# Later placement of the softmax division in the Vector engine's schedule for the attention mix

A Trainium2 kernel in raw Bass, reviewed for correctness before it was run.

## The reference

~~~python
import numpy as np
import jax
import jax.numpy as jnp
def _softmax(x, axis=-1):
    return jax.nn.softmax(x, axis=axis)
def _gelu(x):
    return jax.nn.gelu(x, approximate=True)
def _silu(x):
    return jax.nn.silu(x)
def _sigmoid(x):
    return jax.nn.sigmoid(x)
def _layernorm(x, axis=-1, eps=1e-05):
    m = jnp.mean(x, axis=axis, keepdims=True)
    v = jnp.var(x, axis=axis, keepdims=True)
    return (x - m) / jnp.sqrt(v + eps)
def _scatter_add(tgt, idx, src, axis=0):
    return tgt.at[idx].add(src)
def _segment_sum(src, seg, n):
    return jax.ops.segment_sum(src, seg, n)
kernel_name = 'mk_adaln_d1_jaxref_r4_c55e5d'
def setup_inputs(seed: int=0):
    np.random.seed(seed)
    _w = jnp.asarray
    def _L0_attn_setup():
        import jax, jax.numpy as jnp
        import numpy as np
        B, T = (4, 512)
        D_MODEL = 256
        N_HEADS = 8
        HEAD_DIM = 64
        KV_LRANK = 64
        def _orthogonalize_per_head(w):
            chunks = w.reshape(N_HEADS, HEAD_DIM, D_MODEL)
            def ns(m):
                A = m @ m.T
                Bm = 1.5 * jnp.eye(HEAD_DIM, dtype=m.dtype) - 0.5 * A
                return Bm @ m
            return jax.vmap(ns)(chunks).reshape(w.shape)
        key = jax.random.key(seed)
        ks = jax.random.split(key, 6)
        def lin(k, out_dim, in_dim):
            bound = 1.0 / np.sqrt(in_dim)
            return jax.random.uniform(k, (out_dim, in_dim), jnp.float32, -bound, bound)
        Wq = _orthogonalize_per_head(lin(ks[0], N_HEADS * HEAD_DIM, D_MODEL))
        return {'x': jax.random.normal(ks[1], (B, T, D_MODEL), jnp.float32), 'Wq': Wq, 'Wkv_down': lin(ks[2], KV_LRANK, D_MODEL), 'Wk_up': lin(ks[3], N_HEADS * HEAD_DIM, KV_LRANK), 'Wv_up': lin(ks[4], N_HEADS * HEAD_DIM, KV_LRANK), 'Wo': lin(ks[5], D_MODEL, N_HEADS * HEAD_DIM)}
    _L0_attn_in = _L0_attn_setup()
    def _L0_ffn_setup():
        import jax, jax.numpy as jnp
        import numpy as np
        R = 64
        key = jax.random.key(seed)
        k1, k2, k3 = jax.random.split(key, 3)
        B, S, D_IN, D_OUT = (8, 1024, 256, 256)
        x = jax.random.normal(k1, (B, S, D_IN), dtype=jnp.float32)
        weight = jax.random.normal(k2, (D_OUT, D_IN), dtype=jnp.float32) * (1.0 / np.sqrt(D_IN))
        disha = jax.random.normal(k3, (R, D_OUT), dtype=jnp.float32) * 0.01
        return {'x': x, 'weight': weight, 'disha': disha}
    _L0_ffn_in = _L0_ffn_setup()
    _L0_c = _w((lambda *s: np.random.randn(*s).astype(np.float32) * 0.05)(16, 256))
    _L0_wmod = _w((lambda *s: np.random.randn(*s).astype(np.float32) * 0.05)(256, 6 * 256) * 256 ** (-0.5))
    _d = {'L0_attn_x': _L0_attn_in['x'], 'L0_attn_Wq': _L0_attn_in['Wq'], 'L0_attn_Wkv_down': _L0_attn_in['Wkv_down'], 'L0_attn_Wk_up': _L0_attn_in['Wk_up'], 'L0_attn_Wv_up': _L0_attn_in['Wv_up'], 'L0_attn_Wo': _L0_attn_in['Wo'], 'L0_ffn_weight': _L0_ffn_in['weight'], 'L0_ffn_disha': _L0_ffn_in['disha'], 'L0_c': _L0_c, 'L0_wmod': _L0_wmod}
    _x0 = _d['L0_attn_x']
    _d['L0_attn_x'] = jax.random.normal(jax.random.fold_in(jax.random.key(seed), 1), (16, 1024, 256), dtype=_x0.dtype)
    del _x0
    return _d
def reference(L0_attn_x, L0_attn_Wq, L0_attn_Wkv_down, L0_attn_Wk_up, L0_attn_Wv_up, L0_attn_Wo, L0_ffn_weight, L0_ffn_disha, L0_c, L0_wmod):
    def _L0_attn_ref(x, Wq, Wkv_down, Wk_up, Wv_up, Wo):
        import jax, jax.numpy as jnp
        import numpy as np
        B, T = (4, 512)
        D_MODEL = 256
        N_HEADS = 8
        HEAD_DIM = 64
        KV_LRANK = 64
        def _orthogonalize_per_head(w):
            chunks = w.reshape(N_HEADS, HEAD_DIM, D_MODEL)
            def ns(m):
                A = m @ m.T
                Bm = 1.5 * jnp.eye(HEAD_DIM, dtype=m.dtype) - 0.5 * A
                return Bm @ m
            return jax.vmap(ns)(chunks).reshape(w.shape)
        b, t, _ = x.shape
        q = (x @ Wq.T).reshape(b, t, N_HEADS, HEAD_DIM)
        kv_latent = x @ Wkv_down.T
        k = (kv_latent @ Wk_up.T).reshape(b, t, N_HEADS, HEAD_DIM)
        v = (kv_latent @ Wv_up.T).reshape(b, t, N_HEADS, HEAD_DIM)
        scale = HEAD_DIM ** (-0.5)
        scores = jnp.einsum('bqhd,bkhd->bhqk', q, k) * scale
        attn = jax.nn.softmax(scores, axis=-1)
        out = jnp.einsum('bhqk,bkhd->bqhd', attn, v)
        out = out.reshape(b, t, N_HEADS * HEAD_DIM)
        return out @ Wo.T
    def _L0_ffn_ref(x, weight, disha):
        import jax, jax.numpy as jnp
        import numpy as np
        R = 64
        result = jnp.einsum('bsd,od->bso', x, weight)
        r = disha.shape[0]
        pooled = x.reshape(*x.shape[:-1], x.shape[-1] // r, r).sum(axis=-2)
        return result + pooled @ disha
    x = L0_attn_x
    mod = (_silu(L0_c) @ L0_wmod).reshape(L0_c.shape[0], 6, 1, -1)
    sa, ca, ga, sb, cb, gb = (mod[:, 0], mod[:, 1], mod[:, 2], mod[:, 3], mod[:, 4], mod[:, 5])
    ga = (2 * (ga >= 0) - 1) * jnp.maximum(jnp.abs(ga), 0.25)
    gb = (2 * (gb >= 0) - 1) * jnp.maximum(jnp.abs(gb), 0.25)
    h = _layernorm(x, axis=-1) * (1 + ca) + sa
    x = x + ga * _L0_attn_ref(h, L0_attn_Wq, L0_attn_Wkv_down, L0_attn_Wk_up, L0_attn_Wv_up, L0_attn_Wo)
    h = _layernorm(x, axis=-1) * (1 + cb) + sb
    x = x + gb * _L0_ffn_ref(h, L0_ffn_weight, L0_ffn_disha)
    return x
_drawn_inputs = setup_inputs
def setup_inputs(seed=0):
    import zlib
    import numpy as np
    out = dict(_drawn_inputs(seed))
    spreads = {}
    factors = {'L0_attn_Wq': 8.0,
     'L0_attn_Wkv_down': 8.0,
     'L0_attn_Wk_up': 8.0,
     'L0_attn_Wv_up': 8.0,
     'L0_attn_Wo': 8.0,
     'L0_ffn_weight': 5.997,
     'L0_ffn_disha': 37.496}
    for name, (base, spread) in spreads.items():
        noise = np.random.default_rng([zlib.crc32(name.encode()), seed]).standard_normal(out[name].shape)
        drawn = base * np.exp(spread * noise) if base else spread * noise
        out[name] = jnp.asarray(drawn.astype(out[name].dtype))
    for name, factor in factors.items():
        out[name] = (out[name] * factor).astype(out[name].dtype)
    return out
~~~

## The kernel before

This version passed the check below.

Parts that the change does not touch are left out, as marked.

~~~python
from contextlib import ExitStack
import concourse.bass as bass
from concourse import mybir
P = 128
ALU = mybir.AluOpType
ACT = mybir.ActivationFunctionType
AX_X = mybir.AxisListType.X
F32 = mybir.dt.float32
F32R = mybir.dt.float32r
B, T, D = 16, 1024, 256
H, HD, R = 8, 64, 64
PAIRS = H // 2
HALF = T // 2
NT = T // P
NF = D // P
STEPS = H * NT
SCALE = float(HD) ** -0.5
EPS = 1e-5
GATE_FLOOR = 0.25
CHUNKS = 4
CT = NT // CHUNKS
RING = 4
ADDS = NT - 1
GROUPS = STEPS // NT
SPREAD_LAG, RECIP_LAG, OUT_LAG, BACK_LAG, MIX_LAG = 1, 2, 2, 3, 4
MIXED = 2
MAX_LAG = 48
STATS_STEPS = (2, 2, 3, 4, 8, 8, 9, 9)
APPLY_STEPS = (6, 10)
GATE_STEPS = ((1, 13), (3, 16), (7, 17))
def step_of(kind, i):
    return {
        "norm_t": (10, 12, 14, 15)[i % 4],
        "latent": 15 + 2 * i,
        "values_t": 20 + 2 * i,
        "query": NT * (i + 2) + 2,
        "max_row": STEPS - 4 + NT * i,
        "denominator": NT * (i + 1) + 3,
        "mixed_hi": 18 + NT * i,
        "mixed_lo": 18 + NT * i,
        "out_proj": 24 + NT * i,
        "norm2_t": 30 + NT * i,
        "h2_split": 31 + NT * i,
        "ffn": 36 + NT * i,
    }[kind]
LAST = {
    "mixed_hi": (8, 8, 9, 10),
    "mixed_lo": (8, 8, 10, 11),
    "out_proj": (8, 9, 11, 14),
    "norm2_t": (10, 13, 16, 18),
    "h2_split": (11, 14, 16, 18),
    "ffn": (12, 15, 17, 19),
}
BANK_A = {"norm_t": (2 * NF, 1), "values_t": (2, 1), "max_row": (GROUPS, 1), "denominator": (GROUPS, 0), "norm2_t": (CHUNKS, -1)}
BANK_B = {"latent": (2, 1), "query": (2 * PAIRS, 1), "out_proj": (CHUNKS, -1), "ffn": (CHUNKS, -1)}
class Count:
    def __init__(self, i, per, base):
        self.i, self.per, self.base = i, per, base
    def __add__(self, k):
        if isinstance(k, Count):
            return Count(self.i, self.per + k.per, self.base + k.base)
        return Count(self.i, self.per, self.base + k)
    def __sub__(self, k):
        return self + -k
    def __mul__(self, k):
        return Count(self.i, self.per * k, self.base * k)
    __radd__, __rmul__ = __add__, __mul__
    def value(self):
        return self.i * self.per + self.base
def value(n):
    return n.value() if isinstance(n, Count) else n
class Slot:
    def __init__(self, c, par, has_n=True, has_c=True, has_o=True):
        self.c, self.n, self.o = c, c + 1, c - 1
        self.par = par
        self.has_n, self.has_c, self.has_o = has_n, has_c, has_o
        self.lists = [self._pieces(x) for x in (BANK_A, BANK_B)]
    def _batch(self, which):
        return {1: (self.n, self.has_n), 0: (self.c, self.has_c), -1: (self.o, self.has_o)}[which]
    def step(self, kind, i):
        if kind in LAST and not self.has_c:
            return LAST[kind][i]
        return step_of(kind, i)
    def _pieces(self, bank):
        found = []
        for rank, (kind, (count, which)) in enumerate(bank.items()):
            for i in range(count):
                s = self.step(kind, i)
                w = which
                if s >= STEPS:
                    s, w = s - STEPS, which - 1
                batch, there = self._batch(w)
                if there:
                    found.append((s, rank, kind, i, w))
        return sorted(found)
    def at(self, s):
        return [(kind, i, bank, self._batch(w)[0], w) for bank, pieces in enumerate(self.lists)
                for (t, _, kind, i, w) in pieces if t == s]
    def before(self, bank):
        if isinstance(self.c, int):
            return sum(len(flagged(c).lists[bank]) for c in range(-1, self.c))
        return (self.c - 1) * len(self.lists[bank]) + flagged(1).before(bank)
    def through(self, bank, kind, i):
        names = [(k, j) for (_, _, k, j, _) in self.lists[bank]]
        return self.before(bank) + names.index((kind, i))
    def max_bank(self, m, ps_max, ps_scores):
        return ps_scores if not self.has_c and self.has_n and m % 2 else ps_max
    def max_item(self, s):
        if s >= MAX_LAG:
            return (self.n, s - MAX_LAG) if self.has_n else None
        return (self.c, STEPS - MAX_LAG + s) if self.has_c else None
def flagged(c):
    return Slot(c, c % 2, has_n=c + 1 < B, has_c=0 <= c < B, has_o=c > 0)
def first(z):
    return isinstance(z.n, int) and z.n == 0
def run_slots(eng, body):
    for c in range(-1, B + 1):
        body(flagged(c))
def need(eng, sem, count):
    if isinstance(count, Count):
        assert count.base > 0, "a wait inside the loop is against zero at first"
    if isinstance(count, Count) or count > 0:
        eng.wait_ge(sem, value(count))
# ... lines 124 to 126 left out
def adaln_block(nc, x, wq, wkv_down, wk_up, wv_up, wo, weight, disha, c, wmod, out):
    gates_dram = nc.dram_tensor("gates_scratch", [B, 2 * D], F32, kind="Internal").ap()
    recip_dram = nc.dram_tensor("recip_scratch", [2, T], F32, kind="Internal").ap()
    with ExitStack() as ctx:
        def sb(name, shape, dt=F32):
            return ctx.enter_context(nc.sbuf_tensor(name, shape, dt))
        def psum(name, shape):
            return ctx.enter_context(nc.psum_tensor(name, shape, F32))
        def sem(name):
            return ctx.enter_context(nc.semaphore(name))
# ... lines 137 to 170 left out
        query_m = sb("query_m", [P, 2, T], F32R)
        neg_max = sb("neg_max", [P, STEPS])
        max_row = [sb(f"max_row{i}", [NT, P], F32R) for i in range(2)]
        probs = sb("probs", [P, RING, T])
# ... lines 175 to 278 left out
        def _(sp):
# ... lines 280 to 294 left out
            def slot(z):
                for s in range(STEPS):
                    if s == 0 and z.has_n:
                        if not first(z):
                            need_alone(sp, a_full, z.before(0))
                            sp.dma_start(x_in[:, :, :], x_v[value(z.n)]).then_inc(x_loaded, 16)
                        else:
                            sp.wait_ge(gate_steps, 3 + CHUNKS)
                            for g in range(CHUNKS):
# ... lines 304 to 314 left out
                    if z.has_n and s == step_of("latent", 1) + 2:
                        need_alone(sp, b_drained, z.through(1, "latent", 1) + 1)
                        sp.dma_start(key_lo[1 - z.par][P - 1:P, :].bitcast(F32), ones_row[:, :].bitcast(F32)).then_inc(key_row_set, 16)
                    for j in range(GROUPS):
                        copy, row = STEPS + NT * (j - 1) + 1, step_of("max_row", j) + 1
                        late = row >= STEPS
                        b, there = (z.c, z.has_c) if late else (z.n, z.has_n)
                        if s == copy % STEPS and there:
                            need_alone(sp, scores_ready, 2 * NT * (GROUPS * b + j - 1))
                            if j == 0:
# ... lines 325 to 329 left out
                            sp.dma_start(query_m[:, j % 2, :].rearrange("p (h n) -> p h n", h=2).bitcast(F32),
                                         group_queries(j).bitcast(F32)).then_inc(query_m_copied, 16)
                        if s == row % STEPS and there:
                            need_alone(sp, a_drained, z.through(0, "max_row", j) + 1)
                            need_alone(sp, query_m_copied, 16 * (GROUPS * b + j + 1))
                            need_alone(sp, max_row_set, 16 * (GROUPS * b + j))
                            sp.dma_start(query_m[P - 1:P, j % 2, :].bitcast(F32),
                                         max_row[j % 2][:, :].bitcast(F32)).then_inc(max_row_set, 16)
                    for kind, i, bank, b, w in z.at(s - SPREAD_LAG):
                        if kind == "denominator":
                            need_alone(sp, a_drained, z.through(bank, kind, i) + 1)
                            need_alone(sp, recips_done, GROUPS * b + i)
                            for j in range(2):
                                sp.dma_start(denoms[j * R:(j + 1) * R, :], prob_total[j * R:j * R + 1, :]).then_inc(denoms_spread, 16)
                    for kind, i, bank, b, w in z.at(s - OUT_LAG):
                        if kind == "denominator":
                            need_alone(sp, recips_done, GROUPS * b + i + 1)
                            need_alone(sp, recips_back, 32 * (GROUPS * b + i - 1))
                            sp.dma_start(recip_dram[i % 2:i % 2 + 1, :], denoms_r[:, :]).then_inc(recips_out, 16)
                    for kind, i, bank, b, w in z.at(s - BACK_LAG):
                        if kind == "denominator":
                            need_alone(sp, recips_out, 16 * (GROUPS * b + i + 1))
# ... lines 352 to 362 left out
        def _(pe):
# ... lines 364 to 389 left out
            for h in range(H):
                rows = slice((h % 2) * HD, (h % 2) * HD + HD)
                bank = fold_out[2 * (h % 2) + h // 4]
                p = h // 2
                nc.tensor.matmul(bank[(h % 2) * R:(h % 2) * R + R, (p % 2) * D:(p % 2 + 1) * D],
                                 s_wv[rows, p, :], s_wo_t[rows, p, :], start=True, stop=True)
            for k in range(NF):
# ... lines 397 to 414 left out
            def mix(z, s):
                g, k = divmod(s, NT)
                par = z.par
                if k == 0:
                    need(pe, group_mixed, GROUPS * z.c + g - 1)
                for j in range(2):
                    last = nc.tensor.matmul(ps_mix[g % 2][j * R:j * R + R, :], values[par][:, k, :],
                                     probs[:, s % RING, j * HALF:(j + 1) * HALF],
                                     start=(k == 0), stop=(k == NT - 1))
                if k == NT - 1:
                    last.then_inc(group_done, 1)
            def scores(z, s):
                g, k = divmod(s, NT)
                if z.has_c:
                    if k == 0:
                        need(pe, max_row_set, 16 * (GROUPS * z.c + g + 1))
                    if s == 0:
                        need(pe, key_row_set, 16 * (z.c + 1))
                        if isinstance(z.c, int) and z.c == 0:
                            pe.wait_ge(maxima_done, STEPS - MAX_LAG)
                    for j in range(2):
                        need(pe, exps_done, 2 * (STEPS * z.c + s) - 1 + j)
                        nc.tensor.matmul(ps_score[j], key_hi[z.par][:, k * P:(k + 1) * P],
                                         group_queries(g)[:, j, :], start=True, stop=False)
                        nc.tensor.matmul(ps_score[j], key_lo[z.par][:, k * P:(k + 1) * P],
                                         query_m[:, g % 2, j * HALF:(j + 1) * HALF],
                                         start=False, stop=True).then_inc(scores_ready, 1)
            def maximum(z, s):
                item = z.max_item(s)
                if item:
                    b, m = item
                    gm, unit = divmod(m, NT)
                    hm, qt = 2 * (gm // 2) + unit // 4, 4 * (gm % 2) + unit % 4
                    kpar = (1 - z.par) if s >= MAX_LAG else z.par
                    if m % (2 * NT) == 0:
                        made = ("query", gm + 1)
                        here = made in [p[2:4] for p in z.lists[1] if (p[4] == 0) == (s < MAX_LAG)]
                        need(pe, b_drained, z.through(1, *made) + 1 if here else z.before(1))
                    need(pe, maxima_done, STEPS * b + m - (0 if z.has_c else 1))
                    bank = z.max_bank(m, ps_max, ps_scores)
                    for half in range(2):
                        last = nc.tensor.matmul(bank[:, half * HALF:(half + 1) * HALF],
                                                query[:, hm, qt * P:(qt + 1) * P],
                                                key_hi[kpar][:, half * HALF:(half + 1) * HALF],
                                                start=True, stop=True)
                    last.then_inc(max_scores_ready, 1)
            def side_work(z, s, denominators):
                for kind, i, bank, b, w in z.at(s):
                    if (kind == "denominator") != denominators:
                        continue
                    count = z.through(bank, kind, i)
                    side = ps_side[bank]
                    if kind == "norm_t":
                        half, f = divmod(i, NF)
# ... lines 469 to 492 left out
                    elif kind == "max_row":
                        need(pe, maxima_done, STEPS * b + NT * (i + 1))
                        need(pe, a_drained, count)
                        last = nc.tensor.transpose(side[0:NT, 0:P], neg_max[:, NT * i:NT * (i + 1)], ident[:, :])
# ... lines 497 to 521 left out
                    elif kind == "ffn":
# ... lines 523 to 528 left out
                        for j in range(CT):
                            for q, (hp, wp, f) in enumerate(products):
                                last = nc.tensor.matmul(side[:, j * D:(j + 1) * D], hp[:, f, j * P:(j + 1) * P],
                                                        wp[:, f, :], start=(q == 0), stop=(q == len(products) - 1))
                    last.then_inc(full[bank], 1)
            def mixes(z, s):
                if s == 1 and z.has_o:
                    if not z.has_c:
                        need(pe, exps_done, 2 * STEPS * z.c)
                    zo = Slot(z.o, 1 - z.par)
                    for t in range(STEPS - MIXED, STEPS):
                        mix(zo, t)
                if s > 1 and z.has_c and s % MIXED == 1:
# ... lines 542 to 545 left out
            def slot(z):
                for s in range(STEPS):
                    scores(z, s)
                    maximum(z, s)
# ... lines 550 to 553 left out
            def values_drained(z):
                before = flagged(z.c - 1) if isinstance(z.c, int) else Slot(z.c - 1, 1 - z.par)
                if not isinstance(z.c, int):
                    names = [(kind, i) for (_, _, kind, i, _) in before.lists[0]]
# ... lines 558 to 561 left out
        def _(act):
            act.wait_ge(c_loaded, 32)
            nc.scalar.activation(s_silu[:, 0, :, :], s_c, ACT.Exp, scale=-1.0).then_inc(exp_c_made, 1)
            def split_h2(z, g):
                need(act, a_drained, z.through(0, "norm2_t", g) + 1)
                need(act, b_full, z.through(1, "ffn", g - 1) + 1 if g else z.before(1))
                nc.scalar.activation(h2_hi[:, :, :], h2_t[:, :, :], ACT.Copy).then_inc(h2_hi_done, 1)
            act.wait_ge(fold_a_kept, 8)
            nc.scalar.activation(w_in_hi[:, :, :], s_w_in, ACT.Copy).then_inc(w_hi_done, 1)
            def slot(z):
                for s in range(STEPS):
                    if z.has_c:
                        old = s - RING
                        go, ko = divmod(old, NT)
                        need(act, adds_done, ADDS * (GROUPS * z.c + go) + max(ko, 1))
                        for half in range(2):
                            need(act, scores_ready, 2 * (STEPS * z.c + s) + half + 1)
                            nc.scalar.activation(probs[:, s % RING, half * HALF:(half + 1) * HALF], ps_score[half],
                                                 ACT.Exp, scale=SCALE).then_inc(exps_done, 1)
# ... lines 581 to 587 left out
                    for g in range(CHUNKS):
                        if z.has_o and s == z.step("mixed_hi", g):
                            if g == 0:
                                need(act, group_mixed, GROUPS * (z.o + 1))
                            old = g - 1 if z.has_c else g - 2
                            need(act, b_full, z.through(1, "out_proj", old) + 1 if old >= 0 else z.before(1))
                            nc.scalar.activation(mixed_parts(z, g)[0], mixed[1 - z.par][:, :, g * CT * P:(g + 1) * CT * P],
                                                 ACT.Copy).then_inc(mixed_hi_done, 1)
                    for kind, i, bank, b, w in z.at(s):
                        count = z.through(bank, kind, i)
                        if kind == "query":
                            need(act, b_full, count + 1)
# ... lines 600 to 603 left out
                        elif kind == "latent":
                            need(act, b_full, count + 1)
                            cols = slice(i * HALF, (i + 1) * HALF)
                            nc.scalar.activation(key_hi[1 - z.par][:, cols], ps_b[:, :], ACT.Copy).then_inc(key_hi_done, 1)
                            nc.scalar.activation(latent_t[:, cols], ps_b[:, :], ACT.Copy).then_inc(key_hi_done, 1)
                        elif kind == "norm_t":
# ... lines 610 to 618 left out
                        elif kind == "values_t":
                            need(act, a_full, count + 1)
                            nc.scalar.activation(values[1 - z.par][:, 4 * i:4 * i + 4, :],
                                                 ps_a[:, :].rearrange("p (t n) -> p t n", t=4)[:, :, 0:R],
                                                 ACT.Copy).then_inc(a_drained, 1)
# ... lines 624 to 643 left out
        def _(pool):
# ... lines 645 to 658 left out
            def add_probs(z, s):
# ... lines 660 to 663 left out
                total = prob_sum[g % 2]
                need(pool, exps_done, 2 * (STEPS * z.c + s + 1))
                if k > 1:
                    need(pool, adds_done, done)
                before = probs[:, (s - 1) % RING, :] if k == 1 else total[:, :]
                nc.gpsimd.tensor_tensor(out=total[:, :], in0=before, in1=probs[:, s % RING, :], op=ALU.add).then_inc(adds_done, 1)
            def slot(z):
                for s in range(STEPS):
                    if s == 0 and z.has_o:
                        add_probs(Slot(z.o, 1 - z.par), STEPS - 1)
                    if s > 0 and z.has_c:
                        add_probs(z, s - 1)
                    if s == 0:
                        if z.has_o:
                            need(pool, a_drained, z.before(0))
                            nc.gpsimd.tensor_copy(mod2[:, :], mod_cols[:, bass.ds(value(z.o), 1), 4:8].rearrange("p b k -> p (b k)")).then_inc(mod2_set, 1)
                    if s in APPLY_STEPS and z.has_n:
                        half = APPLY_STEPS.index(s)
                        tiles = slice(half * NT // 2, (half + 1) * NT // 2)
                        need_alone(pool, stats1_steps, 2 * NT * z.n + NT * (half + 1))
                        inverse_root(moments1[:, tiles, :], rstd1[:, :, tiles], rstd1_steps, 3 * (2 * z.n + half))
                        for t in range(NT)[tiles]:
                            nc.gpsimd.tensor_scalar(x_in[:, t, :], x_in[:, t, :], rstd1[:, 2, t:t + 1], rstd1[:, 1, t:t + 1],
                                                    ALU.add, ALU.mult).then_inc(x_normed, 1)
                    if s == APPLY_STEPS[-1] and z.has_n:
                        need(pool, a_drained, z.before(0))
                        if first(z):
                            pool.wait_ge(fold_b_kept, 10)
                        nc.gpsimd.tensor_copy(mod1[:, :], mod_cols[:, bass.ds(value(z.n), 1), 0:4].rearrange("p b k -> p (b k)")).then_inc(mod1_set, 1)
                    if s == GATE_STEPS[0][z.has_c] and z.has_o:
                        need(pool, gates_loaded, 16 * (z.o + 1))
                        need(pool, b_full, z.before(1))
                        nc.gpsimd.tensor_tensor(out=w_out_gated[:, :, :], in0=w_out[:, :, :],
                                                in1=gates[:, 0:1, :].broadcast_to([P, PAIRS, D]), op=ALU.mult).then_inc(gated, 1)
                        nc.gpsimd.tensor_tensor(out=w_ffn_gated[:, :, :], in0=w_ffn[:, :, :],
                                                in1=gates[:, 1:2, :].broadcast_to([P, NF, D]), op=ALU.mult).then_inc(gated, 1)
                    for g in range(CHUNKS):
                        if z.has_o and s == z.step("out_proj", g) + 2:
                            need_alone(pool, stats2_steps, 2 * (NT * z.o + CT * (g + 1)))
                            inverse_root(moments2[g % 2], rstd2[g % 2], rstd2_steps, 3 * (CHUNKS * z.o + g))
                            for j in range(CT):
                                nc.gpsimd.tensor_scalar(normed2(z, g)[:, j, :], x_mid[g][:, j, :], rstd2[g % 2][:, 2, j:j + 1],
                                                        rstd2[g % 2][:, 1, j:j + 1], ALU.add, ALU.mult).then_inc(x_normed2, 1)
            run_slots(pool, slot)
        @block.vector
        def _(dve):
            def statistics(n, t):
                if t == 0:
                    need(dve, x_loaded, 16 * (n + 1))
                nc.vector.bn_stats(stats1[:, t, :], x_in[:, t, :]).then_inc(stats1_steps, 1)
                need_alone(dve, stats1_steps, 2 * (NT * n + t) + 1)
                nc.vector.bn_aggr(moments1[:, t, :], stats1[:, t, :]).then_inc(stats1_steps, 1)
            dve.wait_ge(exp_c_made, 1)
            nc.vector.tensor_scalar(s_silu[:, 1, :, :], s_silu[:, 0, :, :], 1.0, None, ALU.add).then_inc(silu_steps, 1)
            dve.wait_ge(silu_steps, 1)
            nc.vector.reciprocal(s_silu[:, 0, :, :], s_silu[:, 1, :, :]).then_inc(silu_steps, 1)
            dve.wait_ge(silu_steps, 2)
            nc.vector.tensor_tensor(s_silu[:, 2, :, :], s_silu[:, 0, :, :], s_c, ALU.mult).then_inc(silu_steps, 1)
            for t in range(NT):
                statistics(0, t)
            dve.wait_ge(fold_a, 1)
            fold_out = [ps_score[0], ps_score[1], ps_mix[0], ps_mix[1]]
            for f in range(NF):
                for j in range(2):
                    nc.vector.tensor_copy(w_query[:, f, :].rearrange("p (k j n) -> p k j n", k=PAIRS, j=2)[:, :, j, :],
                                          fold_out[2 * f + j][:, 0:PAIRS * R].rearrange("p (k n) -> p k n", k=PAIRS)).then_inc(fold_a_kept, 1)
            for k in range(NF):
                nc.vector.tensor_copy(s_wo_t[:, :, k * P:(k + 1) * P],
                                      ps_max[:, k * HALF:(k + 1) * HALF].rearrange("p (q n) -> p q n", q=PAIRS)).then_inc(fold_a_kept, 1)
            for j in range(2):
                nc.vector.tensor_copy(w_latent[:, :, j * R:(j + 1) * R],
                                      ps_a[:, 0:NF * R].rearrange("p (f n) -> p f n", f=NF)).then_inc(fold_a_kept, 1)
            dve.wait_ge(fold_a, 2)
            sign, size = s_gate[0], s_gate[1]
            raw = ps_b[0:B, :].rearrange("p (j n) -> p j n", j=2)
            nc.vector.tensor_scalar(sign, raw, 0.0, 2.0, ALU.is_ge, ALU.mult).then_inc(fold_a_kept, 1)
            dve.wait_ge(fold_a_kept, 9)
            nc.vector.tensor_scalar(sign, sign, -1.0, None, ALU.add).then_inc(gate_steps, 1)
            dve.wait_ge(gate_steps, 1)
            nc.vector.tensor_tensor(size, raw, sign, ALU.mult).then_inc(gate_steps, 1)
            dve.wait_ge(gate_steps, 2)
            nc.vector.tensor_scalar(size, size, GATE_FLOOR, None, ALU.max).then_inc(gate_steps, 1)
            dve.wait_ge(gate_steps, 3)
            for g in range(CHUNKS):
                j, cols = g // 2, slice(g % 2 * P, (g % 2 + 1) * P)
                nc.vector.tensor_tensor(s_gate[g][:, j, cols], size[:, j, cols], sign[:, j, cols], ALU.mult).then_inc(gate_steps, 1)
            dve.wait_ge(fold_b, 1)
            for j in range(2):
                for k in range(2):
                    nc.vector.tensor_copy(w_out[j * R:(j + 1) * R, 2 * k:2 * k + 2, :],
                                          fold_out[2 * j + k][j * R:(j + 1) * R, :].rearrange("p (q n) -> p q n", q=2)).then_inc(fold_b_kept, 1)
            for k in range(NF):
                nc.vector.tensor_tensor(w_ffn[:, k, :], ps_max[:, k * HALF:k * HALF + D], s_disha, ALU.add).then_inc(fold_b_kept, 1)
            cols = ps_a[:, 0:8 * B].rearrange("p (j b) -> p b j", b=B)
            for j in range(2):
                nc.vector.tensor_scalar(mod_cols[:, :, 4 * j:4 * j + 4], cols[:, :, 4 * j:4 * j + 4], 0.0, None, ALU.add).then_inc(fold_b_kept, 1)
            dve.wait_ge(fold_b_kept, 8)
            for j in range(2):
                nc.vector.tensor_scalar(mod_cols[:, :, 4 * j:4 * j + 2], mod_cols[:, :, 4 * j:4 * j + 2], 1.0, None, ALU.add).then_inc(fold_b_kept, 1)
            def divide(z, s):
                for kind, i, bank, b, w in z.at(s - RECIP_LAG):
                    if kind == "denominator":
                        need(dve, denoms_spread, 32 * (GROUPS * b + i + 1))
                        need(dve, recips_out, 16 * (GROUPS * b + i))
                        nc.vector.reciprocal(denoms_r[:, :], denoms[:, :]).then_inc(recips_done, 1)
                for kind, i, bank, b, w in z.at(s - MIX_LAG):
                    if kind == "denominator":
                        need(dve, recips_back, 32 * (GROUPS * b + i + 1))
                        need(dve, group_done, GROUPS * b + i + 1)
                        mpar = z.par if w == 0 else 1 - z.par
                        p, half = divmod(i, 2)
                        nc.vector.tensor_tensor(mixed[mpar][:, p, half * HALF:(half + 1) * HALF], ps_mix[i % 2][:, :],
                                                recip[:, :], ALU.mult).then_inc(group_mixed, 1)
            dve.wait_ge(w_hi_done, 1)
            nc.vector.tensor_tensor(w_in_lo[:, :, :], s_w_in, w_in_hi[:, :, :].bitcast(F32), ALU.subtract).then_inc(w_split, 1)
            def slot(z):
                for s in range(STEPS):
                    item = z.max_item(s)
                    if item:
                        b, m = item
                        need(dve, max_scores_ready, STEPS * b + m + 1)
                        nc.vector.tensor_reduce(neg_max[:, m:m + 1], z.max_bank(m, ps_max, ps_scores)[:, :], AX_X, ALU.max, negate=True).then_inc(maxima_done, 1)
                    divide(z, s)
                    if s == GATE_STEPS[2][z.has_c] and z.has_o:
                        need(dve, w_out_hi_done, z.o + 1)
                        nc.vector.tensor_tensor(w_out_lo[:, :, :], w_out_gated[:, :, :], w_out_hi[:, :, :].bitcast(F32),
                                                ALU.subtract).then_inc(w_out_split, 1)
                        need(dve, w_ffn_hi_done, z.o + 1)
                        nc.vector.tensor_tensor(w_ffn_lo[:, :, :], w_ffn_gated, w_ffn_hi[:, :, :].bitcast(F32),
                                                ALU.subtract).then_inc(w_ffn_split, 1)
                    for g in range(CHUNKS):
                        if z.has_o and s == z.step("mixed_lo", g):
                            need(dve, mixed_hi_done, CHUNKS * z.o + g + 1)
                            hi, lo = mixed_parts(z, g)
                            nc.vector.tensor_tensor(lo, mixed[1 - z.par][:, :, g * CT * P:(g + 1) * CT * P],
                                                    hi.bitcast(F32), ALU.subtract).then_inc(mixed_split, 1)
                    for kind, i, bank, b, w in z.at(s - 1):
                        if kind == "norm_t":
                            need(dve, h_hi_done, 2 * NF * b + i + 1)
                            need(dve, a_drained, z.through(bank, kind, i) + 1)
                            half, f = divmod(i, NF)
                            cols = slice(half * HALF, (half + 1) * HALF)
                            nc.vector.tensor_tensor(h_lo[:, f, cols], h_whole[:, i % 2, :], h_hi[:, f, cols].bitcast(F32),
                                                    ALU.subtract).then_inc(h_split, 1)
                    for t in range(NT):
                        if z.has_n and not first(z) and s == STATS_STEPS[t]:
                            statistics(z.n, t)
                    for g in range(CHUNKS):
                        if z.has_o and s == z.step("h2_split", g):
                            need(dve, h2_hi_done, CHUNKS * z.o + g + 1)
                            nc.vector.tensor_tensor(h2_lo[:, :, :], h2_t[:, :, :], h2_hi[:, :, :].bitcast(F32),
                                                    ALU.subtract).then_inc(h2_split, 1)
                    for kind, i, bank, b, w in z.at(s):
                        if bank == 0:
                            continue
                        count = z.through(bank, kind, i)
                        if kind == "query":
                            need(dve, query_hi_done, 4 * PAIRS * b + 2 * (i + 1))
                            p, half = divmod(i, 2)
                            cols = slice(half * HALF, (half + 1) * HALF)
                            for j in range(2):
                                last = nc.vector.tensor_tensor(query[R:P, 2 * p + j, cols], ps_b[j * R:(j + 1) * R, :],
                                                               query[0:R, 2 * p + j, cols].bitcast(F32), ALU.subtract)
                            last.then_inc(b_drained, 1)
                        elif kind == "latent":
                            need(dve, key_hi_done, 4 * b + 2 * (i + 1))
                            cols = slice(i * HALF, (i + 1) * HALF)
                            nc.vector.tensor_tensor(key_lo[1 - z.par][:, cols], ps_b[:, :],
                                                    key_hi[1 - z.par][:, cols].bitcast(F32), ALU.subtract).then_inc(b_drained, 1)
                        elif kind == "out_proj":
                            need(dve, b_full, count + 1)
                            need(dve, x_mid_loaded[i], 16 * (b + 1))
                            nc.vector.tensor_tensor(x_mid[i][:, :, :], ps_b[:, :].rearrange("p (j d) -> p j d", j=CT),
                                                    x_mid[i][:, :, :], ALU.add).then_inc(b_drained, 1)
                            need(dve, b_drained, count + 1)
                            for j in range(CT):
                                nc.vector.bn_stats(stats2[i % 2][:, j, :], x_mid[i][:, j, :]).then_inc(stats2_steps, 1)
                            need_alone(dve, stats2_steps, 2 * (NT * b + CT * i) + CT)
                            for j in range(CT):
                                nc.vector.bn_aggr(moments2[i % 2][:, j, :], stats2[i % 2][:, j, :]).then_inc(stats2_steps, 1)
                        elif kind == "ffn":
                            need(dve, b_full, count + 1)
                            nc.vector.tensor_tensor(x_mid[i][:, :, :], ps_b[:, :].rearrange("p (j d) -> p j d", j=CT),
                                                    x_mid[i][:, :, :], ALU.add).then_inc(b_drained, 1)
            run_slots(dve, slot)
_INS = ['L0_attn_x', 'L0_attn_Wq', 'L0_attn_Wkv_down', 'L0_attn_Wk_up', 'L0_attn_Wv_up', 'L0_attn_Wo',
        'L0_ffn_weight', 'L0_ffn_disha', 'L0_c', 'L0_wmod']
_OUTS = [((B, T, D), 'float32')]
def kernel(**inputs):
    import numpy as _np
    import concourse.bacc as _bacc
    from concourse import mybir as _mybir
    from concourse.bass_utils import run_bass_kernel_spmd as _run
    nc = _bacc.Bacc("TRN2", target_bir_lowering=False, num_devices=1)
    arrays, args = {}, []
    for name in _INS:
        a = _np.ascontiguousarray(inputs[name])
        arrays[f"in_{name}_dram"] = a
        args.append(nc.dram_tensor(f"in_{name}_dram", a.shape, _mybir.dt.from_np(a.dtype), kind="ExternalInput").ap())
    for i, (shape, dtype) in enumerate(_OUTS):
        dt = _mybir.dt.from_np(_np.dtype(dtype))
        args.append(nc.dram_tensor(f"out_{i}_dram", shape, dt, kind="ExternalOutput").ap())
    adaln_block(nc, *args)
    r = _run(nc, [arrays], core_ids=[0])
    got = tuple(r.results[0][f"out_{i}_dram"] for i in range(len(_OUTS)))
    return got[0]
~~~

## The change

The change moves the step at which the Vector engine multiplies each finished group's mix in PSUM by its reciprocal denominators. `MIX_LAG` goes from 4 to 6, so the DRAM round trip of the reciprocals has two more steps to finish before the in-order Vector queue has to wait on it. Group 6's division now falls past the end of its batch's slot. The lookup therefore wraps: for `s < MIX_LAG` it takes the previous slot `flagged(z.c - 1)`, and that slot's parity selects the `mixed` buffer.

~~~diff
--- before.py
+++ after.py
@@ -21,9 +21,9 @@
 CT = NT // CHUNKS
 RING = 4
 ADDS = NT - 1
 GROUPS = STEPS // NT
-SPREAD_LAG, RECIP_LAG, OUT_LAG, BACK_LAG, MIX_LAG = 1, 2, 2, 3, 4
+SPREAD_LAG, RECIP_LAG, OUT_LAG, BACK_LAG, MIX_LAG = 1, 2, 2, 3, 6
 MIXED = 2
 MAX_LAG = 48
 STATS_STEPS = (2, 2, 3, 4, 8, 8, 9, 9)
 APPLY_STEPS = (6, 10)
@@ -765,13 +765,14 @@
                     if kind == "denominator":
                         need(dve, denoms_spread, 32 * (GROUPS * b + i + 1))
                         need(dve, recips_out, 16 * (GROUPS * b + i))
                         nc.vector.reciprocal(denoms_r[:, :], denoms[:, :]).then_inc(recips_done, 1)
-                for kind, i, bank, b, w in z.at(s - MIX_LAG):
+                zb = z if s >= MIX_LAG else flagged(z.c - 1)
+                for kind, i, bank, b, w in zb.at((s - MIX_LAG) % STEPS):
                     if kind == "denominator":
                         need(dve, recips_back, 32 * (GROUPS * b + i + 1))
                         need(dve, group_done, GROUPS * b + i + 1)
-                        mpar = z.par if w == 0 else 1 - z.par
+                        mpar = zb.par if w == 0 else 1 - zb.par
                         p, half = divmod(i, 2)
                         nc.vector.tensor_tensor(mixed[mpar][:, p, half * HALF:(half + 1) * HALF], ps_mix[i % 2][:, :],
                                                 recip[:, :], ALU.mult).then_inc(group_mixed, 1)
             dve.wait_ge(w_hi_done, 1)
~~~

## The check

The check is the build for the chip, then a run in the instruction-level simulator with its race detector on. The run must end, and the outputs must be finite and agree with the reference within bounds. The ways it can end:

A. it passes
B. a data race: two accesses to the same memory (SBUF, PSUM or DRAM) that nothing orders, a PSUM bank conflict among them
C. a semaphore race: a wait that different increments can meet, or an increment or clear that is not ordered with a wait and can change what the wait sees
D. deadlock or hang: instructions wait on each other for ever, whether the build finds the cycle, the simulator stops, or the run times out
E. NaN or inf turns up in an output or on the way
F. wrong values: finite, but they differ from the reference by more than the check allows
G. a read of memory that was never written or still holds another tile's data, or an access out of bounds
H. the build refuses the kernel: no space, an operand or instruction that the hardware rules do not allow, or a check of the builder such as low-precision accumulation
I. the chip stops the program with an error

## The review, before the run

**Where the division now lands.** NT = 8 and STEPS = 64. Denominator `i` sits at `NT * (i + 1) + 3`: steps 11, 19, …, 59 for i = 0..6, and 67 for i = 7, which wraps to step 3 of the next slot. With lag 4 the divisions ran at 15, 23, …, 63, and at step 7 of the next slot. With lag 6 they run at 17, 25, …, 57, then step 1 of the next slot (i = 6) and step 9 of the next slot (i = 7).

**Wrapped lookup.** Safe.
- At slot c, s = 1, `(1 - 6) % 64` = 59, so `flagged(c - 1)` yields i = 6 with w = 0 and b = c-1. `mpar = zb.par` is that batch's parity.
- At s = 9, `zb` is `z`, w = -1 and `1 - zb.par` is right.
- `flagged(-2)` and `flagged(-1)` have neither `has_c` nor `has_o`, so they yield no denominators.
- Slot 16 reaches `flagged(15)`, so group 6 of batch 15 is not lost. Each batch still gives 8 increments of `group_mixed`, 128 in all.

**`ps_mix` reuse.** Safe.
- The Tensor engine starts group g behind `need(pe, group_mixed, GROUPS * z.c + g - 1)`. The visible s == 1 case mixes t = 62 and 63, which suggests a start near step 8g+3.
- Group g-2 is divided at 8g+1, still earlier.
- The read waits on `group_done`, so bank access is ordered both ways.

**`recip` reuse.** The next group's reciprocal runs at 8(i+2)+5 on the Vector engine, after the division at 8(i+2)+1. The old order between them is kept. Some of the SP waits are not shown, but the change does not weaken them.

**`mixed` parity buffers, steady slots.** Group 7 of the old batch is divided at step 9. `mixed_hi` first runs at 18 and `mixed_lo` at 18. Safe.

**Tail slot, c = 16.** This place deserves the least trust. `has_c` is false, so `Slot.step` uses `LAST`, which the change leaves alone: `"mixed_hi": (8, 8, 9, 10)` and `"mixed_lo": (8, 8, 10, 11)`. Those numbers fit a last division at step 7. That division is now at step 9.

1. ScalarE at s = 8, g = 0 executes `need(act, group_mixed, GROUPS * (z.o + 1))`, a wait for 128. Batches 0..14 gave 120, and groups 0..6 of batch 15 gave 7, the last of them at step 1 of this slot. The count is 127.
2. VectorE at s = 8 calls `divide(z, 8)`. It looks up denominators at step 2 for the division, and there are none.
3. VectorE then reaches `s == z.step("mixed_lo", g)` for g = 0 and executes `need(dve, mixed_hi_done, CHUNKS * z.o + g + 1)`, a wait for 61. Batches 0..14 gave 60. The 61st comes from the ScalarE activation that is blocked behind 128.
4. The 128th increment of `group_mixed` is the VectorE division at s = 9, later in the same in-order queue.

VectorE waits for ScalarE, and ScalarE waits for a VectorE instruction behind that wait. No other engine increments either semaphore in the code shown, and the left-out pieces would have to contain a second producer to break the cycle. This does not depend on timing.

**Anything earlier.** Slots -1 to 15 have their waits met in order. Slot -1 also lacks `has_c`, but with `has_o` false it never reaches the `LAST` steps. No shape, dtype or numeric operation changes, so values would be unchanged if the run could finish.

Chances: A 3%, B 2%, C 1%, D 91%, E 0.5%, F 1%, G 0.5%, H 0.5%, I 0.5%.

Forecast: D

## The result

The version deadlocked.

~~~text
DeadlockException: Deadlock detected!
simulate(): machine quiescent with 7 timeline(s) still parked — deadlock:
  core 0 I-20973: parked on SemWait { wait: SyncWait { sync_type: semaphore, id: 141, ant_name: Some("mixed_split"), wait_mode: sem_ge_imm, wait_value: Some(61), wait_reg: None }, receive_overhead_ns: 12 }
  core 0 I-28417: parked on SemWait { wait: SyncWait { sync_type: semaphore, id: 154, ant_name: Some("group_mixed"), wait_mode: sem_ge_imm, wait_value: Some(128), wait_reg: None }, receive_overhead_ns: 4 }
  core 0 I-32133: parked on SemWait { wait: SyncWait { sync_type: semaphore, id: 161, ant_name: Some("stats2_steps"), wait_mode: sem_ge_imm, wait_value: Some(244), wait_reg: None }, receive_overhead_ns: 8 }
  core 0 I-37221: parked on SemWait { wait: SyncWait { sync_type: semaphore, id: 140, ant_name: Some("mixed_hi_done"), wait_mode: sem_ge_imm, wait_value: Some(61), wait_reg: None }, receive_overhead_ns: 7 }
  core 0 I-37223: parked on DeviceAcquire { device: Engine { engine: DVE, component: WAIT_STAGE }, role: OTHER, parts: DeviceParts { mask: 65535, mode: 0 } }
  core 0 I-37225: parked on DeviceAcquire { device: Engine { engine: DVE, component: WAIT_STAGE }, role: OTHER, parts: DeviceParts { mask: 65535, mode: 0 } }
  core 0 I-3909: parked on SemWait { wait: SyncWait { sync_type: semaphore, id: 133, ant_name: Some("b_drained"), wait_mode: sem_ge_imm, wait_value: Some(284), wait_reg: None }, receive_overhead_ns: 0 }
  Core 0: ACT waits for DVE, DVE waits for ACT.
  Core 0: ACT is stuck at I-28417 (EventSemaphore, just before kernel.py:594): group_mixed (Sem154) is 127 and must be >= 128. DVE I-37236 (TensorTensor, kernel.py:776) would add 1, but comes 10 instructions after I-37221, where DVE is stuck.
  Core 0: DVE is stuck at I-37221 (TensorTensor, kernel.py:799): mixed_hi_done (Sem140) is 60 and must be >= 61. ACT I-28418 (Activation, kernel.py:594) would add 1, but comes 1 instruction after I-28417, where ACT is stuck; 3 more instructions would add to it.
  Core 0: SP is stuck at I-3909 (EventSemaphore, just before kernel.py:358): b_drained (Sem133) is 280 and must be >= 284. DVE I-37226 (TensorTensor, kernel.py:837) would add 1, but comes 3 instructions after I-37221, where DVE is stuck; 7 more instructions would add to it.
  Core 0: PL is stuck at I-32133 (EventSemaphore, just before kernel.py:653): stats2_steps (Sem161) is 240 and must be >= 244. DVE I-37228 (BNStats, kernel.py:841) would add 1, but comes 4 instructions after I-37221, where DVE is stuck; 15 more instructions would add to it.
[cut]
~~~

## The repair

A later version passed the same check. Against the failing version:

~~~diff
--- before.py
+++ after.py
@@ -38,24 +38,24 @@
         "denominator": NT * (i + 1) + 3,
         "mixed_hi": 18 + NT * i,
         "mixed_lo": 18 + NT * i,
         "out_proj": 24 + NT * i,
         "norm2_t": 30 + NT * i,
         "h2_split": 31 + NT * i,
         "ffn": 36 + NT * i,
     }[kind]
 LAST = {
-    "mixed_hi": (8, 8, 9, 10),
-    "mixed_lo": (8, 8, 10, 11),
-    "out_proj": (8, 9, 11, 14),
-    "norm2_t": (10, 13, 16, 18),
-    "h2_split": (11, 14, 16, 18),
-    "ffn": (12, 15, 17, 19),
+    "mixed_hi": (9, 9, 10, 11),
+    "mixed_lo": (9, 9, 11, 12),
+    "out_proj": (9, 10, 12, 15),
+    "norm2_t": (11, 14, 17, 19),
+    "h2_split": (12, 15, 17, 19),
+    "ffn": (13, 16, 18, 20),
 }
 BANK_A = {"norm_t": (2 * NF, 1), "values_t": (2, 1), "max_row": (GROUPS, 1), "denominator": (GROUPS, 0), "norm2_t": (CHUNKS, -1)}
 BANK_B = {"latent": (2, 1), "query": (2 * PAIRS, 1), "out_proj": (CHUNKS, -1), "ffn": (CHUNKS, -1)}
 class Count:
     def __init__(self, i, per, base):
         self.i, self.per, self.base = i, per, base
     def __add__(self, k):
         if isinstance(k, Count):
             return Count(self.i, self.per + k.per, self.base + k.base)
~~~

## Why

**The fault.** `MIX_LAG` moved from 4 to 6, while the drain schedule in `LAST` stayed where it was. Denominator 7 of a batch sits at `NT * (i + 1) + 3` = 67, which is step 3 of the next slot. Its division, in `divide`, therefore moved from step 7 to step 9 of that slot. In the last slot, c = 16, `has_c` is false, so `Slot.step` takes its values from `LAST`, with `"mixed_hi": (8, 8, 9, 10)` and `"mixed_lo": (8, 8, 10, 11)`. At lag 4 the division at step 7 came just before step 8. At lag 6 it comes just after.

**Code order, slot 16.**
- VectorE, step 1: the division of group 6 of batch 15 raises `group_mixed` to 15 · 8 + 7 = 127.
- VectorE, step 8: `divide` finds no denominator at step 2. The loop then reaches `mixed_lo`, whose wait `CHUNKS * z.o + g + 1` is 61 for g = 0. This is I-37221.
- VectorE, step 9: the division of group 7 would raise `group_mixed` to 128. This is I-37236, ten instructions after I-37221.
- ScalarE, step 8: `need(act, group_mixed, GROUPS * (z.o + 1))` asks for 128 (I-28417). The activation that raises `mixed_hi_done` to 61 is the next instruction, I-28418.

ScalarE stands at its wait because the increment it needs lies behind VectorE's wait. VectorE stands at its wait because the increment it needs lies behind ScalarE's wait. The tool reports this pair, with counts of 127 and 60.

The other waits follow from it. `mixed_split` ≥ 61 needs the blocked subtraction. `b_drained` stands at 280 because the eight drains of batch 15's `out_proj` and `ffn` are missing from 16 · 18 = 288. `stats2_steps` stands at 15 · 16 = 240.

**The repair.** It adds one to every entry of `LAST` and keeps lag 6.
- With `mixed_lo` at 9, VectorE meets the division first, because `divide(z, s)` stands before the `mixed_lo` loop within a step. The count reaches 128, ScalarE proceeds, and 61 follows. This breaks the cycle itself; no wait is weakened or removed.
- `out_proj` has to move for chunk 0 as well. Its VectorE drain waits on `b_full`. At step 8 it would again stand before the division, while the projection uses parts that ScalarE copies after its wait for 128, which the division meets. Group 7 writes the upper token half of `mixed`, so chunk 0 depends on it through that wait and not through its data. The tool shows this order: the `b_drained` add I-37226 comes three instructions after I-37221, so before I-37236.
- Moving `mixed_hi` keeps ScalarE in step with VectorE. By reading, its wait for 128 at step 8 would be met once VectorE no longer blocks first (not run).
- The shifts of `norm2_t`, `h2_split` and `ffn` keep the old spacing. They do not touch the reported cycle.

**Not settled.** No run shows `mixed_lo` and `out_proj` moved alone, so whether the later rows had to move is open. Some of the waits involved are left out above. That the wrapped lookup and its parity give right values is supported by the repaired version, which keeps lag 6 and passes; no fragment of the repair changes that code in the printed diff.

## On a chip

Yes, the kernel would hang on a chip. The Trainium skill, PSUM page, gives the ScalarE and VectorE queues as strict FIFO, so neither engine can reach the increment that stands behind its own wait, and the page on debugging hangs lists an unsatisfiable set of semaphore waits as a cause. The status reported at the execution timeout is not shown by any run here.

## The review in hindsight

The review was right, in letter and in mechanism. The deciding step was to leave the steady slots, where `mixed_hi` runs at 18 and has room, and to place the moved division against `LAST` in slot 16: "Those numbers fit a last division at step 7. That division is now at step 9." It then counted `group_mixed` to 127 against 128 and `mixed_hi_done` to 60 against 61, and put both in code order, which the tool confirmed number for number.

One thing is missing. It stopped at `mixed_lo`. The `out_proj` drain for chunk 0 is also at step 8 on VectorE and also precedes the division, so a fix that moved only the two `mixed` rows would meet a second block (by reading, not run). The line `"out_proj": (8, 9, 11, 14)` together with `need(dve, b_full, count + 1)` shows the place of that wait; the projection's own waits are left out above, and the parked wait on `mixed_split` ≥ 61 fits them. Its sentence that slots -1 to 15 have their waits met in order is broader than the waits it worked through.

## What to carry to other kernels

When a lag constant delays a producer in a hand-written schedule, compute its new step in every kind of slot, including the last one, and compare it with every consumer step in any special table for that slot. A table of literal steps that was tuned against the old lag does not follow the constant. If a consumer's wait on an in-order engine cannot be met until a producer on that engine has run, the producer must come first in that engine's code; otherwise the wait closes a cycle, directly or by a round trip through another engine. Check every wait on that engine between the consumer's step and the producer's new step, not only the first.
